# Conditioned token mixing, attention, grouped convolution and 4-bit feed-forward block

A Trainium2 kernel in raw Bass, and a series of changes to it. Each change is traced through the code, then its result is given.

The kernel handles the 64 sequences in 16 units of two 128-row tiles, and each engine runs its own unrolled program of 20 iterations by 16 slots, with the units in flight offset by one iteration per stage. The tensor engine transposes x, projects it to q, k and v, applies the per-sequence mixing matrices in `mix_t`, convolves, transposes back and does the final linear. The scalar engine evacuates PSUM and takes the exponentials, the vector engine does the attention arithmetic and the residual, gpsimd adds residual terms, and the sync queue moves data through `mixed_dram` and `x1_dram`. Buffers such as `prob`, `x1_p`, `x_c` and `p_conv` serve setup first and the main loop afterwards. Counting semaphores alone order the engines, so every wait must be met by work that is not queued behind it.

## The inputs

The reference program's inputs, by name, type and shape:

~~~text
x: float32 [64, 64, 1024]
cond_128: float32 [64, 128]
fside_S_0: float32 [64]
L0_cond_W0: float32 [128, 128]
L0_cond_b0: float32 [128]
L0_cond_W1: float32 [128, 128]
L0_cond_b1: float32 [128]
L0_cond_W2: float32 [128, 8]
L0_cond_b2: float32 [8]
L0_cond_weight: float32 [8, 64, 64, 1]
L0_cond_bias_k: float32 [8, 64]
L0_attn_Wq: float32 [1024, 32, 32]
L0_attn_bq: float32 [32, 32]
L0_attn_Wk: float32 [1024, 32, 1]
L0_attn_bk: float32 [32, 1]
L0_attn_Wv: float32 [1024, 32, 1]
L0_attn_bv: float32 [32, 1]
L0_cond2_weight: float32 [64, 16, 9]
L0_cond2_c_weight: float32 [64, 128]
L0_ffn_packed_weight: uint8 [512, 1024]
L0_ffn_scale: float32 []
L0_ffn_zero_point: float32 []
L0_ffn_bias: float32 [1024]
~~~

## The kernel

This version passes the check below.

~~~python
import concourse.bass as bass
from concourse import mybir
from contextlib import ExitStack
F32 = mybir.dt.float32
F32R = mybir.dt.float32r
I32 = mybir.dt.int32
U8 = mybir.dt.uint8
ALU = mybir.AluOpType
ACT = mybir.ActivationFunctionType
AX = mybir.AxisListType
P = 128
B, S, D = 64, 64, 1024
DH, NH = 32, 32
KE = 8
R = D // P
G, CG = 4, 16
TAPS, PAD = 9, 4
UB = 4
TU = 2
UT = UB * S
NU = B // UB
NT = NU * TU
SLOTS = 16
W3 = 3 * DH
COLS = 1 + G * UB * (P + 1)
HALF = D // 2
ZLIM = 1000.0
NX = 5
COLS_AT = {"cond": (0, B), "w0": (B, P), "w1": (B + P, P), "w2": (B + 2 * P, KE), "b0": (B + 2 * P + KE, 1),
           "b1": (B + 2 * P + KE + 1, 1), "cbias": (B + 2 * P + KE + 2, G), "part": (B + 2 * P + KE + 2 + G, 1)}
NCOLS = B + 2 * P + KE + 3 + G
ROW_AT = {"scale": 0, "zero": 1, "b2": 2, "bk": 2 + KE, "bv": 2 + KE + DH}
NROW = 2 + KE + 2 * DH
def block_program(nc, x, cols, row, mix_w, wq, bq, wkv, conv_w, ctx_w, packed_t, ffn_bias, out):
    ctx = ExitStack()
    with ctx:
        def sb(name, shape, dt=F32):
            return ctx.enter_context(nc.sbuf_tensor(name, shape, dt))
        def ps(name):
            return ctx.enter_context(nc.psum_tensor(name, [P, 512], F32))
        def sem(name):
            return ctx.enter_context(nc.semaphore(name))
        x_nat = sb("x_nat", [P, NX, TU, D])
        x_t = sb("x_t", [P, TU, R, P])
        x1_p = sb("x1_p", [P, TU, R, P])
        x_c = sb("x_c", [P, UB * G, P])
        w3 = sb("w3", [P, R, W3])
        z_sb = sb("z_sb", [P, TU, W3])
        qkv_bias = sb("qkv_bias", [P, TU, W3])
        qkv = sb("qkv", [P, TU, W3])
        prob = sb("prob", [P, TU, DH, DH])
        k_max = sb("k_max", [P, TU])
        k_min = sb("k_min", [P, TU])
        top = sb("top", [P, TU, DH])
        top2 = sb("top2", [P, TU, DH])
        den = sb("den", [P, TU, DH])
        rden = sb("rden", [P, TU, DH])
        num = sb("num", [P, TU, DH])
        o_sb = sb("o_sb", [P, TU, DH])
        c_in = sb("c_in", [P, 2, COLS], F32R)
        y_in = sb("y_in", [P, 2, COLS], F32R)
        c_hi, c_lo, y_hi, y_lo = c_in[:, 0, :], c_in[:, 1, :], y_in[:, 0, :], y_in[:, 1, :]
        u_sb = sb("u_sb", [P, 2, UB * P])
        u_hi = sb("u_hi", [P, 2, R, UT], F32R)
        u_lo = sb("u_lo", [P, 2, R, UT], F32R)
        w_ffn = sb("w_ffn", [P, R, D], F32R)
        cw_hi = sb("cw_hi", [P, 2, G, P], F32R)
        cw_lo = sb("cw_lo", [P, 2, G, P], F32R)
        mix_t = sb("mix_t", [P, NT, S])
        ffn_b = sb("ffn_b", [P, D])
        rest_hi = sb("rest_hi", [P, P], F32R)
        rest_lo = sb("rest_lo", [P, P], F32R)
        ident = sb("ident", [P, P])
        ones = sb("ones", [P, P])
        cols_sb = sb("cols_sb", [P, NCOLS])
        row_sb = sb("row_sb", [P, NROW])
        cond_sb, w0_sb, w1_sb, w2_sb, b0_sb, b1_sb, cbias_sb, part_sb = (
            cols_sb[:, at:at + n] for at, n in COLS_AT.values())
        sc = row_sb[:, 0:1]
        b2_sb = row_sb[0:B, ROW_AT["b2"]:ROW_AT["b2"] + KE]
        h_sb = sb("h_sb", [P, 2, B])
        att = sb("att", [B, 4, KE])
        att_s = sb("att_s", [B, 4])
        att_r = sb("att_r", [B, 3 * KE], F32R)
        att_t = sb("att_t", [3 * KE, B], F32R)
        mix_bias = sb("mix_bias", [P, NT])
        u_bias = sb("u_bias", [P, G, B])
        zp = sb("zp", [P, 5])
        zi = sb("zi", [P, 1], I32)
        flag = sb("flag", [1, 2], I32)
        bias3 = sb("bias3", [P, W3])
        col3 = sb("col3", [P, W3])
        cw = u_sb[:, :, :].rearrange("p y (g n) -> p y g n", g=G)
        def halves(t, rows):
            return t[rows, :, :, :].rearrange("p a b c -> p (a b c)")
        ew = slice(0, 3 * KE)
        mixw = halves(prob, ew), halves(x1_p, ew)
        mixw_hi = (u_hi[ew, 0, :, :].rearrange("k r t -> k (r t)"), u_hi[ew, 1, :, :].rearrange("k r t -> k (r t)"))
        mixw_r = (u_lo[ew, 0, :, :].rearrange("k r t -> k (r t)"), u_lo[ew, 1, :, :].rearrange("k r t -> k (r t)"))
        mixed = halves(prob, slice(0, B)), halves(x1_p, slice(0, B))
        packed = x_c[:, G:3 * G, :].rearrange("p n m -> p (n m)").bitcast(U8).rearrange("p (r n) -> p r n", n=HALF)
        low4 = x_nat[:, 4, 0, :].bitcast(U8).rearrange("p (r n) -> p r n", n=HALF)
        ctx_sb = x_c[:, 0:G, :]
        bq_tmp = ffn_b[:, :].rearrange("p (d h) -> p d h", h=NH)
        mixb_sb = qkv[0:2 * KE, :, :].rearrange("k t w -> k (t w)")[:, 0:P]
        p_z, p_sm, p_conv, p_ut = (ps(n) for n in ("p_z", "p_sm", "p_conv", "p_ut"))
        p_xt = [ps("p_xt0"), ps("p_xt1")]
        p_f = [ps("p_f0"), ps("p_f1")]
        p_mixed = [p_f[0], p_f[1], p_ut, p_z]
        mixed_dram = nc.dram_tensor("mixed_dram", [B, S * S], F32).ap()
        x1_dram = nc.dram_tensor("x1_dram", [B * S, R, P], F32).ap()
        s_small = sem("s_small")
        s_small2 = sem("s_small2")
        s_wq = [sem(f"s_wq{i}") for i in range(4)]
        s_wkv = sem("s_wkv")
        s_mw = [sem(f"s_mw{j}") for j in range(2)]
        s_pk = sem("s_pk")
        s_cw = sem("s_cw")
        s_x = [sem(f"s_xload{i}") for i in range(NX)]
        s_out = [sem(f"s_out{i}") for i in range(NX)]
        s_yd = [sem(f"s_yd{g}") for g in range(G)]
        s_pool0 = sem("s_pool0")
        s_pe0 = sem("s_pe0")
        s_act0 = sem("s_act0")
        s_mwh = sem("s_mwh")
        s_mwr = sem("s_mwr")
        s_att = sem("s_att")
        s_mixb = sem("s_mixb")
        s_zp = sem("s_zp")
        s_flag = sem("s_flag")
        s_rest = sem("s_rest")
        s_nib = sem("s_nib")
        s_col = sem("s_col")
        s_ub = sem("s_ub")
        s_mixed = sem("s_mixed")
        s_mixedc = sem("s_mixedc")
        s_mixedd = [sem(f"s_mixedd{n}") for n in range(2)]
        s_mixt = [sem(f"s_mixt{n}") for n in range(2)]
        s_bq = sem("s_bq")
        s_bqr = sem("s_bqr")
        s_ffb = sem("s_ffb")
        s_w3 = sem("s_w3")
        s_wf = sem("s_wf")
        s_xt = sem("s_xt")
        s_xtc = sem("s_xtc")
        s_z = sem("s_z")
        s_zc = sem("s_zc")
        s_mix = sem("s_mix")
        s_qb = sem("s_qb")
        s_qkv = sem("s_qkv")
        s_top = sem("s_top")
        s_score = sem("s_score")
        s_sub = sem("s_sub")
        s_exp = sem("s_exp")
        s_den = sem("s_den")
        s_pv = sem("s_pv")
        s_num = sem("s_num")
        s_rden = sem("s_rden")
        s_o = sem("s_o")
        s_x1 = sem("s_x1")
        s_x1p = sem("s_x1p")
        s_xb = sem("s_xb")
        s_x1s = [sem(f"s_x1s{t}") for t in range(TU)]
        s_xc = sem("s_xc")
        s_x2h = sem("s_x2h")
        s_x2l = sem("s_x2l")
        s_conv = sem("s_conv")
        s_u = sem("s_u")
        s_ut = sem("s_ut")
        s_uth = sem("s_uth")
        s_utl = sem("s_utl")
        s_f = sem("s_f")
        s_res = sem("s_res")
        block = ctx.enter_context(nc.Block())
        def xbuf(u):
            return x_nat[:, u % NX, :, :]
        def col(g, n):
            return 1 + (g * UB + n) * (P + 1)
        def runs(t, g):
            return t[:, col(g, 0):col(g, 0) + UB * (P + 1)].rearrange("p (n c) -> p n c", c=P + 1)[:, :, 0:P]
        def ut_view(t, u, g):
            v = t[:, u % 2, :, :].rearrange("p r (n c) -> p n r c", n=UB)
            return v[:, :, :, g * CG:(g + 1) * CG]
        N_SMALL, N_SMALL2 = 3, 1
        N_CW = 2 * R
        NI = NU + 4
        XT_SLOT = (0, 1, 2, 3)
        Z_SLOT = (4, 6)
        MIX_SLOT = (7, 8)
        TOP_SLOT = 8
        SCORE_SLOT = (9, 11)
        SUB_SLOT = (10, 12)
        EXP_SLOT = (11, 13)
        DEN_SLOT = (12, 14)
        PV_SLOT = (13, 15)
        NUM_SLOT = (15, 16)
        O_SLOT = (16, 17)
        X1_SLOT = (1, 2)
        X1P_SLOT = (3, 4)
        XC_SLOT = 5
        X2_SLOT = (10, 11, 13, 14)
        BIAS_SLOT = 4
        CONV_SLOT = (0, 3, 6, 9)
        UT_SLOT = (2, 5, 8, 11)
        FINISH_SLOT = (4, 8, 12)
        CONVERT_SLOT = (7, 15)
        AHEAD = 9
        XT_AHEAD = (9, 10, 12, 13)
        Z_AHEAD = (12, 14)
        EXP0_SLOT = (8, 11)
        X20_SLOT = (12, 13, 14, 15)
        X1P1_SLOT = (0, 1)
        XC1_SLOT = 2
        MIX2_SLOT = (0, 1)
        TOP2_SLOT = 1
        SCORE2_SLOT = (1, 2)
        SUB2_SLOT = (1, 2)
        EXP2_SLOT = (3, 4)
        CONV0_SLOT = (1, 2, 3, 4)
        UT0_SLOT = (3, 4, 5, 6)
        def conv_bank(c, g):
            return p_f[0] if c == 0 and g % 2 else p_conv
        def x1p_slots(b):
            return X1P1_SLOT if b == 1 else X1P_SLOT
        def mix_slots(a):
            return MIX2_SLOT if a == 2 else MIX_SLOT
        def x2_slots(b):
            return X20_SLOT if b == 0 else X2_SLOT
        def stage_a(i, slot):
            if slot >= AHEAD:
                return (i + 1, XT_AHEAD, Z_AHEAD) if i < 2 else (i, (), ())
            return (i, (), ()) if i in (1, 2) or i >= NU else (i, XT_SLOT, Z_SLOT)
        def stage_c(c):
            return ((), ()) if not 0 <= c < NU else (CONV0_SLOT, UT0_SLOT) if c == 0 else (CONV_SLOT, UT_SLOT)
        @block.sync
        def _(eng):
            def load_x(u):
                if u >= NX:
                    eng.wait_ge(s_out[u % NX], 32 * (u // NX))
                for t in range(TU):
                    row = (u * TU + t) * P
                    eng.dma_start(x_nat[:, u % NX, t, :], x[row:row + P, :]).then_inc(s_x[u % NX], 16)
            def load_first(u):
                eng.wait_ge(s_w3, u)
                load_x(u)
            def store(d, t):
                eng.wait_ge(s_res, 4 * d + 2 * t + 2)
                row = (d * TU + t) * P
                eng.dma_start(out[row:row + P, :], x_nat[:, d % NX, t, :]).then_inc(s_out[d % NX], 16)
            eng.dma_start(cols_sb[:, :], cols).then_inc(s_small, 16)
            eng.dma_start(row_sb[:, :], row.broadcast_to([P, NROW])).then_inc(s_small, 16)
            for j in range(2):
                eng.dma_start(mixw[j], mix_w[:, P + 2048 * j:P + 2048 * j + 2048]).then_inc(s_mw[j], 16)
            eng.dma_start(mixb_sb, mix_w[0:2 * KE, 0:P]).then_inc(s_small, 16)
            load_x(0)
            for c in range(4):
                eng.dma_start(x_nat[:, 1 + c, :, :], wq[:, 2 * c:2 * c + 2, :]).then_inc(s_wq[c], 16)
            parts = (0, B // 4), (B // 4, B)
            for j in range(2):
                eng.wait_ge(s_mixedc, 4 * (j + 1))
                b0, b1 = parts[0]
                eng.dma_start(mixed_dram[b0:b1, 2048 * j:2048 * j + 2048], mixed[j][b0:b1, :]).then_inc(s_mixedd[0], 16)
            b0, b1 = parts[1]
            for j in range(2):
                eng.dma_start(mixed_dram[b0:b1, 2048 * j:2048 * j + 2048], mixed[j][b0:b1, :]).then_inc(s_mixedd[1], 16)
            for n, (b0, b1) in enumerate(parts):
                eng.wait_ge(s_mixedd[n], 32)
                for h in range(2):
                    eng.dma_start(mix_t[h * S:h * S + S, b0 // 2:b1 // 2, :],
                                  mixed_dram[b0:b1, :].rearrange("(t h) (i s) -> h i t s", h=2, i=S)[h]).then_inc(s_mixt[n], 16)
                if n == 0:
                    load_first(1)
            load_first(2)
            eng.wait_ge(s_bqr, 1)
            eng.dma_start(ffn_b[:, :], ffn_bias.broadcast_to([P, D])).then_inc(s_ffb, 16)
            for i in range(NI):
                a, b, d = i, i - 1, i - 3
                for slot in range(SLOTS):
                    if slot == 2 and 0 <= d - 1 < NU:
                        store(d - 1, 1)
                    if slot == 2 and a >= 1 and 3 <= a + 1 < NU:
                        if a + 1 < NX:
                            eng.wait_ge(s_w3, a + 1)
                        if a + 1 == NX - 1:
                            eng.wait_ge(s_wf, 1)
                        load_x(a + 1)
                    if 0 <= b < NU and slot in x1p_slots(b):
                        t = x1p_slots(b).index(slot)
                        eng.wait_ge(s_x1p, TU * b + t + 1)
                        at = (b * TU + t) * P
                        eng.dma_start(x1_dram[at:at + P], x1_p[:, t, :, :]).then_inc(s_x1s[t], 16)
                    if 0 <= b < NU and slot == (XC1_SLOT if b == 1 else XC_SLOT):
                        for t in range(TU):
                            eng.wait_ge(s_x1s[t], 16 * (b + 1))
                        if b == 0:
                            eng.wait_ge(s_ub, 1)
                            eng.wait_ge(s_wf, 2)
                        if b:
                            eng.wait_ge(s_x2l, G * b)
                        for r in range(R):
                            eng.dma_start(x_c[r * CG:(r + 1) * CG, :, :],
                                          x1_dram[b * UT:(b + 1) * UT, r, :].rearrange("(n c) m -> c n m", c=CG)).then_inc(s_xc, 16)
                    if 0 <= b < NU and slot in x2_slots(b):
                        g = x2_slots(b).index(slot)
                        eng.wait_ge(s_x2h, G * b + g + 1)
                        eng.wait_ge(s_x2l, G * b + g + 1)
                        if b:
                            eng.wait_ge(s_conv, G * (b - 1) + g + 1)
                        c0, n = col(g, 0), UB * (P + 1) - 1
                        src, dst = c_in[:, :, :].bitcast(F32), y_in[:, :, :].bitcast(F32)
                        eng.dma_start(dst[0:64, :, c0:c0 + n], src[0:64, :, c0 + 1:c0 + 1 + n]).then_inc(s_yd[g], 16)
                        eng.dma_start(dst[64:P, :, c0:c0 + n], src[64:P, :, c0 - 1:c0 - 1 + n]).then_inc(s_yd[g], 16)
                    if 0 <= d < NU and slot == 9:
                        store(d, 0)
            for k in range(NX):
                eng.wait_ge(s_out[k], 32 * len(range(k, NU, NX)))
        @block.gpsimd
        def _(eng):
            eng.memset(ident[:, :], 0.0).then_inc(s_pool0, 1)
            eng.memset(u_sb[:, :, :], 0.0).then_inc(s_pool0, 1)
            eng.memset(ones[:, :], 1.0).then_inc(s_pool0, 1)
            eng.wait_ge(s_pool0, 3)
            eng.affine_select(out=ident[:, :], in_=ident[:, :], compare_op=ALU.not_equal, fill=1.0,
                              base=0, pattern=[[-1, P]], channel_multiplier=1).then_inc(s_pool0, 1)
            for t in (c_in, y_in):
                eng.memset(t[:, :, 0:COLS:P + 1].bitcast(F32), 0.0).then_inc(s_pool0, 1)
            for r in range(R):
                lo, hi = max(0, r - PAD), min(R - 1, r + PAD)
                eng.dma_start(cw[r * CG:(r + 1) * CG, 0, :, lo * CG:(hi + 1) * CG],
                              conv_w[:, :, (lo - r + PAD) * CG:(hi - r + PAD + 1) * CG]).then_inc(s_cw, 16)
                lo, hi, k = (r + PAD, R - 1, 0) if r < PAD else (0, r - PAD, 12 - r)
                eng.dma_start(cw[r * CG:(r + 1) * CG, 1, :, lo * CG:(hi + 1) * CG],
                              conv_w[:, :, k * CG:(k + hi - lo + 1) * CG]).then_inc(s_cw, 16)
            eng.wait_ge(s_cw, 16 * N_CW)
            eng.tensor_copy(cw_hi[:, :, :, :], cw).then_inc(s_pool0, 1)
            eng.wait_ge(s_pool0, 7)
            eng.tensor_tensor(cw_lo[:, :, :, :], cw, cw_hi[:, :, :, :].bitcast(F32), ALU.subtract).then_inc(s_pool0, 1)
            for i in range(NI):
                b = i - 1
                for slot in range(SLOTS):
                    if 0 <= b < NU and slot in X1_SLOT:
                        t = X1_SLOT.index(slot)
                        eng.wait_ge(s_o, TU * b + t + 1)
                        xv = xbuf(b)[:, t, :].rearrange("p (d h) -> p d h", h=NH)
                        eng.tensor_tensor(xv, xv, o_sb[:, t, :].unsqueeze(2).broadcast_to([P, DH, NH]), ALU.add).then_inc(s_x1, 1)
                    if 0 <= b < NU and slot == BIAS_SLOT:
                        if b == 0:
                            eng.wait_ge(s_ffb, 16)
                        eng.wait_ge(s_x1p, TU * (b + 1))
                        eng.tensor_tensor(xbuf(b), xbuf(b), ffn_b[:, :].unsqueeze(1).broadcast_to([P, TU, D]), ALU.add).then_inc(s_xb, 1)
                    if 0 <= b < NU and slot in x2_slots(b):
                        g = x2_slots(b).index(slot)
                        eng.wait_ge(s_x2h, G * b + g + 1)
                        eng.tensor_tensor(runs(c_lo, g), x_c[:, g::G, :], runs(c_hi, g).bitcast(F32), ALU.subtract).then_inc(s_x2l, 1)
        @block.scalar
        def _(eng):
            for n, bias in enumerate((b0_sb, b1_sb)):
                eng.wait_ge(s_pe0, n + 1)
                eng.activation(h_sb[:, n, :], p_sm[:, 64 * n:64 * n + 64], ACT.Gelu, bias=bias).then_inc(s_act0, 1)
            eng.wait_ge(s_att, 3)
            eng.activation(att[:, 1, :], att[:, 0, :], ACT.Exp, accum_out=att_s[:, 2:3]).then_inc(s_act0, 1)
            eng.dma_start(w3[:, :, DH:W3], wkv).then_inc(s_wkv, 16)
            eng.dma_start(bq_tmp, bq.broadcast_to([P, DH * NH]).rearrange("p (d h) -> p d h", h=NH)).then_inc(s_bq, 16)
            for c in range(8):
                eng.wait_ge(s_mixed, c + 1)
                eng.activation(mixed[c // 4][:, 512 * (c % 4):512 * (c % 4) + 512], p_mixed[c % 4][0:B, :], ACT.Copy).then_inc(s_mixedc, 1)
            eng.dma_start(packed, packed_t).then_inc(s_pk, 16)
            eng.dma_start(ctx_sb, ctx_w).then_inc(s_small2, 16)
            def convert_weights(half):
                eng.wait_ge(s_nib, half + 1)
                eng.activation(w_ffn[:, :, half:D:2], (low4, packed)[half], ACT.Identity, bias=zp[:, 4:5]).then_inc(s_wf, 1)
            def xt_copy(a, k):
                eng.wait_ge(s_xt, 4 * a + k + 1)
                t, r0 = k // 2, 4 * (k % 2)
                if a and k % 2 == 0:
                    eng.wait_ge(s_z, TU * (a - 1) + t + 1)
                eng.activation(x_t[:, t, r0:r0 + 4, :], p_xt[k % 2][:, :].rearrange("p (r t) -> p r t", t=P), ACT.Copy).then_inc(s_xtc, 1)
            def z_copy(a, t):
                eng.wait_ge(s_z, TU * a + t + 1)
                if a:
                    eng.wait_ge(s_mix, TU * (a - 1) + t + 1)
                eng.activation(z_sb[:, t, :], p_z[:, 0:W3], ACT.Copy).then_inc(s_zc, 1)
            def x1_permute(b, t):
                eng.wait_ge(s_x1, TU * b + t + 1)
                if b:
                    eng.wait_ge(s_x1s[t], 16 * b)
                eng.activation(x1_p[:, t, :, :], xbuf(b)[:, t, :].rearrange("p (m r) -> p r m", r=R), ACT.Copy).then_inc(s_x1p, 1)
            def x2_hi(b, g):
                eng.wait_ge(s_xc, 16 * R * (b + 1))
                if b:
                    eng.wait_ge(s_conv, G * (b - 1) + g + 1)
                eng.activation(runs(c_hi, g), x_c[:, g::G, :], ACT.Copy).then_inc(s_x2h, 1)
            def ut_hi(c, g):
                eng.wait_ge(s_ut, G * c + g + 1)
                if c >= 2:
                    eng.wait_ge(s_f, 4 * (c - 1))
                eng.activation(ut_view(u_hi, c, g),
                               p_ut[:, :].rearrange("p (n r c) -> p n r c", n=UB, r=R), ACT.Copy).then_inc(s_uth, 1)
            def u_copy(c, g):
                eng.wait_ge(s_conv, G * c + g + 1)
                if c or g >= 2:
                    eng.wait_ge(s_ut, G * c + g - 1)
                elif g == 0:
                    eng.wait_ge(s_ub, 1)
                for n in range(UB):
                    ins = eng.activation(u_sb[:, g % 2, n * P:(n + 1) * P], conv_bank(c, g)[:, n * P:(n + 1) * P], ACT.Identity,
                                         bias=u_bias[:, g, UB * c + n:UB * c + n + 1], scale=sc)
                ins.then_inc(s_u, 1)
            for i in range(NI):
                a, b, c = i, i - 1, i - 2
                for slot in range(SLOTS):
                    (xa, xt_slots, z_slots), (conv_slots, ut_slots) = stage_a(i, slot), stage_c(c)
                    if slot in conv_slots:
                        u_copy(c, conv_slots.index(slot))
                    if slot in xt_slots:
                        xt_copy(xa, xt_slots.index(slot))
                    if slot in ut_slots:
                        ut_hi(c, ut_slots.index(slot))
                    if 0 <= b < NU and slot in x2_slots(b):
                        x2_hi(b, x2_slots(b).index(slot))
                    if 0 <= b < NU and slot in x1p_slots(b):
                        x1_permute(b, x1p_slots(b).index(slot))
                    if slot in z_slots:
                        z_copy(xa, z_slots.index(slot))
                    exp_slots = EXP_SLOT if a > 2 else EXP2_SLOT if a == 2 else EXP0_SLOT
                    if a < NU and slot in exp_slots:
                        t = exp_slots.index(slot)
                        eng.wait_ge(s_sub, TU * a + t + 1)
                        flat = prob[:, t, :, :].rearrange("p d e -> p (d e)")
                        eng.activation(flat, flat, ACT.Exp, scale=float(DH) ** -0.5).then_inc(s_exp, 1)
                    if i == 0 and slot in CONVERT_SLOT:
                        convert_weights(CONVERT_SLOT.index(slot))
        @block.vector
        def _(eng):
            def chunk_sum(c):
                eng.wait_ge(s_wq[c], 16)
                eng.tensor_reduce(w3[:, 2 * c:2 * c + 2, 0:DH],
                                  x_nat[:, 1 + c, :, :].rearrange("p t (d h) -> p t d h", h=NH), AX.X, ALU.add).then_inc(s_w3, 1)
            for j in range(2):
                eng.wait_ge(s_mw[j], 16)
                eng.tensor_copy(mixw_hi[j], mixw[j]).then_inc(s_mwh, 1)
            eng.wait_ge(s_small, 16 * N_SMALL)
            for j in range(2):
                eng.wait_ge(s_mwh, j + 1)
                eng.scalar_tensor_tensor(out=mixw_r[j], in0=mixw_hi[j].bitcast(F32), scalar=part_sb[ew, :], in1=mixw[j],
                                         op0=ALU.mult, op1=ALU.add).then_inc(s_mwr, 1)
            eng.wait_ge(s_pe0, 3)
            eng.tensor_tensor(att[:, 0, :], p_sm[0:B, 128:128 + KE], b2_sb, ALU.add).then_inc(s_att, 1)
            eng.wait_ge(s_att, 1)
            eng.tensor_reduce(att_s[:, 0:1], att[:, 0, :], AX.X, ALU.max).then_inc(s_att, 1)
            eng.wait_ge(s_att, 2)
            eng.tensor_scalar(att[:, 0, :], att[:, 0, :], att_s[:, 0:1], None, ALU.subtract).then_inc(s_att, 1)
            eng.wait_ge(s_act0, 3)
            eng.reciprocal(att_s[:, 3:4], att_s[:, 2:3]).then_inc(s_att, 1)
            eng.wait_ge(s_att, 4)
            eng.tensor_scalar(att[:, 2, :], att[:, 1, :], att_s[:, 3:4], None, ALU.mult).then_inc(s_att, 1)
            eng.wait_ge(s_att, 5)
            for n in (0, 2):
                eng.tensor_copy(att_r[:, n * KE:n * KE + KE], att[:, 2, :]).then_inc(s_att, 1)
            eng.wait_ge(s_att, 6)
            eng.tensor_tensor(att_r[:, KE:2 * KE], att[:, 2, :], att_r[:, 0:KE].bitcast(F32), ALU.subtract).then_inc(s_att, 1)
            eng.wait_ge(s_pe0, 4)
            eng.tensor_copy(att_t[:, :], p_sm[0:3 * KE, 192:192 + B]).then_inc(s_att, 1)
            eng.wait_ge(s_pe0, 5)
            for h in range(2):
                eng.tensor_copy(mix_bias[h * S:h * S + S, :], p_sm[h * S:h * S + S, 256 + h:256 + B:2]).then_inc(s_mixb, 1)
            zero = row_sb[:, ROW_AT["zero"]:ROW_AT["zero"] + 1]
            eng.tensor_scalar(zp[:, 1:2], zero, ZLIM, -ZLIM, ALU.min, ALU.max).then_inc(s_zp, 1)
            eng.wait_ge(s_zp, 1)
            eng.tensor_copy(zi[:, :], zp[:, 1:2]).then_inc(s_zp, 1)
            eng.wait_ge(s_zp, 2)
            eng.tensor_copy(zp[:, 2:3], zi[:, :]).then_inc(s_zp, 1)
            eng.wait_ge(s_zp, 3)
            eng.tensor_tensor(zp[:, 3:4], zp[:, 2:3], zero, ALU.subtract).then_inc(s_zp, 1)
            eng.tensor_scalar(zp[:, 4:5], zp[:, 2:3], -1.0, None, ALU.mult).then_inc(s_zp, 1)
            eng.wait_ge(s_zp, 4)
            rest = zp[:, 3:4].broadcast_to([P, P])
            eng.tensor_scalar(flag[0:1, 0:1], zp[0:1, 3:4], 0.0, None, ALU.not_equal).then_inc(s_flag, 1)
            eng.tensor_copy(rest_hi[:, :], rest).then_inc(s_rest, 1)
            eng.wait_ge(s_rest, 1)
            eng.tensor_tensor(rest_lo[:, :], rest, rest_hi[:, :].bitcast(F32), ALU.subtract).then_inc(s_rest, 1)
            for c in range(4):
                chunk_sum(c)
            eng.wait_ge(s_bq, 16)
            eng.tensor_reduce(bias3[:, 0:DH], bq_tmp, AX.X, ALU.add).then_inc(s_bqr, 1)
            eng.tensor_copy(bias3[:, DH:W3], row_sb[:, ROW_AT["bk"]:ROW_AT["bk"] + 2 * DH]).then_inc(s_bqr, 1)
            eng.wait_ge(s_pk, 16)
            eng.wait_ge(s_w3, 4)
            eng.tensor_scalar(low4, packed, 15, None, ALU.bitwise_and).then_inc(s_nib, 1)
            eng.wait_ge(s_nib, 1)
            eng.tensor_scalar(packed, packed, 4, None, ALU.logical_shift_right).then_inc(s_nib, 1)
            eng.wait_ge(s_pe0, 6)
            eng.tensor_copy(col3[:, :], p_sm[:, 320:320 + W3]).then_inc(s_col, 1)
            def bias_of_u():
                eng.wait_ge(s_pe0, 7)
                for g in range(G):
                    ins = eng.tensor_scalar(u_bias[:, g, :], p_conv[:, B * g:B * g + B], cbias_sb[:, g:g + 1], sc, ALU.add, ALU.mult)
                ins.then_inc(s_ub, 1)
            def softmax_top(a):
                q, k = qkv[:, :, 0:DH], qkv[:, :, DH:2 * DH]
                eng.wait_ge(s_qkv, a + 1)
                for dst, op in ((k_max, ALU.max), (k_min, ALU.min)):
                    eng.tensor_reduce(dst[:, :], k, AX.X, op).then_inc(s_top, 1)
                for n, (dst, src) in enumerate(((top, k_max), (top2, k_min))):
                    eng.wait_ge(s_top, 5 * a + n + 1)
                    eng.tensor_tensor(dst[:, :, :], q, src[:, :].unsqueeze(2).broadcast_to([P, TU, DH]), ALU.mult).then_inc(s_top, 1)
                eng.wait_ge(s_top, 5 * a + 4)
                eng.tensor_tensor(top[:, :, :], top[:, :, :], top2[:, :, :], ALU.max).then_inc(s_top, 1)
            def down(v):
                return v.unsqueeze(2).broadcast_to([P, DH, DH])
            def along(v):
                return v.unsqueeze(1).broadcast_to([P, DH, DH])
            def score(a, t):
                if a == 0:
                    eng.wait_ge(s_mixedd[1], 32)
                eng.tensor_tensor(prob[:, t, :, :], down(qkv[:, t, 0:DH]), along(qkv[:, t, DH:2 * DH]), ALU.mult).then_inc(s_score, 1)
            def subtract(a, t):
                eng.wait_ge(s_score, TU * a + t + 1)
                eng.wait_ge(s_top, 5 * a + 5)
                eng.tensor_tensor(prob[:, t, :, :], prob[:, t, :, :], down(top[:, t, :]), ALU.subtract).then_inc(s_sub, 1)
            def sum_exp(a, t):
                eng.wait_ge(s_exp, TU * a + t + 1)
                eng.tensor_reduce(den[:, t, :], prob[:, t, :, :], AX.X, ALU.add).then_inc(s_den, 1)
            def times_v(a, t):
                eng.wait_ge(s_den, TU * a + t + 1)
                eng.tensor_tensor(prob[:, t, :, :], prob[:, t, :, :], along(qkv[:, t, 2 * DH:]), ALU.mult).then_inc(s_pv, 1)
            def sum_v(b, t):
                eng.wait_ge(s_pv, TU * b + t + 1)
                eng.tensor_reduce(num[:, t, :], prob[:, t, :, :], AX.X, ALU.add).then_inc(s_num, 1)
            def divide(b, t):
                eng.wait_ge(s_den, TU * b + t + 1)
                eng.reciprocal(rden[:, t, :], den[:, t, :]).then_inc(s_rden, 1)
                eng.wait_ge(s_num, TU * b + t + 1)
                eng.wait_ge(s_rden, TU * b + t + 1)
                if b:
                    eng.wait_ge(s_x1, TU * (b - 1) + t + 1)
                eng.tensor_tensor(o_sb[:, t, :], num[:, t, :], rden[:, t, :], ALU.mult).then_inc(s_o, 1)
            def finish(d, f):
                t, j = f // 2, f % 2
                eng.wait_ge(s_f, 4 * d + f + 1)
                if f == 0:
                    eng.wait_ge(s_xb, d + 1)
                part = x_nat[:, d % NX, t, j * HALF:(j + 1) * HALF]
                eng.tensor_tensor(part, p_f[f % 2][:, :], part, ALU.add).then_inc(s_res, 1)
            for i in range(NI):
                a, b, c, d = i, i - 1, i - 2, i - 3
                for slot in range(SLOTS):
                    if slot == 0 and 0 <= d - 1 < NU:
                        finish(d - 1, 3)
                    if slot in FINISH_SLOT and 0 <= d < NU:
                        finish(d, FINISH_SLOT.index(slot))
                    ut_slots = stage_c(c)[1]
                    if slot in ut_slots:
                        g = ut_slots.index(slot)
                        eng.wait_ge(s_uth, G * c + g + 1)
                        eng.tensor_tensor(ut_view(u_lo, c, g), p_ut[:, :].rearrange("p (n r c) -> p n r c", n=UB, r=R),
                                          ut_view(u_hi, c, g).bitcast(F32), ALU.subtract).then_inc(s_utl, 1)
                    for u, at in ((a, slot), (b, slot + SLOTS)):
                        if 0 <= u < NU and at in NUM_SLOT:
                            sum_v(u, NUM_SLOT.index(at))
                        if 0 <= u < NU and at in O_SLOT:
                            divide(u, O_SLOT.index(at))
                    if a < NU and slot == (TOP2_SLOT if a == 2 else TOP_SLOT):
                        if a == 0:
                            eng.wait_ge(s_col, 1)
                            eng.wait_ge(s_bqr, 2)
                        for t in range(TU):
                            eng.scalar_tensor_tensor(out=qkv_bias[:, t, :], in0=col3[:, :], scalar=mix_bias[:, TU * a + t:TU * a + t + 1],
                                                     in1=bias3[:, :], op0=ALU.mult, op1=ALU.add).then_inc(s_qb, 1)
                        eng.wait_ge(s_qb, TU * (a + 1))
                        eng.wait_ge(s_mix, TU * (a + 1))
                        eng.tensor_tensor(qkv[:, :, :], p_sm[:, 0:TU * W3].rearrange("p (t w) -> p t w", t=TU),
                                          qkv_bias[:, :, :], ALU.add).then_inc(s_qkv, 1)
                        softmax_top(a)
                    if a < NU:
                        for at, what in ((SCORE2_SLOT if a == 2 else SCORE_SLOT, score), (SUB2_SLOT if a == 2 else SUB_SLOT, subtract),
                                         (DEN_SLOT, sum_exp), (PV_SLOT, times_v)):
                            if slot in at:
                                what(a, at.index(slot))
                    if i == 0 and slot == SLOTS - 1:
                        bias_of_u()
        @block.tensor
        def _(eng):
            mm = eng.matmul
            def transpose_x(a, k):
                if k == 0:
                    eng.wait_ge(s_x[a % NX], 32 * (a // NX + 1))
                if a or k >= 2:
                    eng.wait_ge(s_xtc, 4 * a + k - 1)
                t, r0 = k // 2, 4 * (k % 2)
                for r in range(4):
                    last = eng.transpose(p_xt[k % 2][:, r * P:(r + 1) * P], x_nat[:, a % NX, t, r0 + r:D:R], ident[:, :])
                last.then_inc(s_xt, 1)
            def project(a, t):
                if a == 0 and t == 0:
                    eng.wait_ge(s_w3, 4)
                    eng.wait_ge(s_wkv, 16)
                eng.wait_ge(s_xtc, 4 * a + 2 * t + 2)
                if a or t:
                    eng.wait_ge(s_zc, TU * a + t)
                else:
                    eng.wait_ge(s_mixedc, 8)
                for r in range(R):
                    last = mm(p_z[:, 0:W3], x_t[:, t, r, :], w3[:, r, :], start=(r == 0), stop=(r == R - 1))
                last.then_inc(s_z, 1)
            def mix(a, t):
                if t == 0:
                    if a == 0:
                        eng.wait_ge(s_mixt[0], 32)
                        eng.wait_ge(s_col, 1)
                    else:
                        eng.wait_ge(s_qkv, a)
                if a == NU // 4 and t == 0:
                    eng.wait_ge(s_mixt[1], 32)
                eng.wait_ge(s_zc, TU * a + t + 1)
                for h in range(2):
                    rows = slice(h * S, h * S + S)
                    last = mm(p_sm[rows, W3 * t:W3 * t + W3], mix_t[rows, TU * a + t, :], z_sb[rows, t, :], start=True, stop=True)
                last.then_inc(s_mix, 1)
            def conv(c, g):
                if c == 0 and g == 0:
                    eng.wait_ge(s_pool0, 8)
                before = G * c + g - (1 if c == 0 else 0)
                if before > 0:
                    eng.wait_ge(s_u, before)
                eng.wait_ge(s_x2l, G * c + g + 1)
                n = 0
                for k, (hi, lo) in enumerate(((c_hi, c_lo), (y_hi, y_lo))):
                    if k == 1:
                        eng.wait_ge(s_yd[g], 32 * (c + 1))
                    for w, src in ((cw_hi, hi), (cw_hi, lo), (cw_lo, hi)):
                        last = mm(conv_bank(c, g)[:, :], w[:, k, g, :], runs(src, g), start=(n == 0), stop=(n == 5))
                        n += 1
                last.then_inc(s_conv, 1)
            def transpose_u(c, g):
                eng.wait_ge(s_u, G * c + g + 1)
                if c or g:
                    eng.wait_ge(s_utl, G * c + g)
                for n in range(UB):
                    last = eng.transpose(p_ut[:, n * P:(n + 1) * P], u_sb[:, g % 2, n * P:(n + 1) * P], ident[:, :])
                last.then_inc(s_ut, 1)
            def linear(d, slot):
                f, q = slot // 4, slot % 4
                t, j = f // 2, f % 2
                if q == 0:
                    if f == 0:
                        if d == 0:
                            eng.wait_ge(s_wf, 2)
                        eng.wait_ge(s_utl, G * (d + 1))
                    if d or f >= 2:
                        eng.wait_ge(s_res, 4 * d + f - 1)
                if q == 3:
                    with eng.If(inexact != 0):
                        for r in range(R):
                            for u in (u_hi, u_lo):
                                for w in (rest_hi, rest_lo):
                                    mm(p_f[f % 2][:, :], u[:, d % 2, r, t * P:(t + 1) * P],
                                       w[:, :].unsqueeze(1).broadcast_to([P, HALF // P, P]), start=False, stop=False)
                for r in (2 * q, 2 * q + 1):
                    for u in (u_hi, u_lo):
                        last = mm(p_f[f % 2][:, :], u[:, d % 2, r, t * P:(t + 1) * P], w_ffn[:, r, j * HALF:(j + 1) * HALF],
                                  start=(r == 0 and u is u_hi), stop=(r == R - 1 and u is u_lo))
                if q == 3:
                    last.then_inc(s_f, 1)
            eng.wait_ge(s_small, 16 * N_SMALL)
            mm(p_sm[:, 0:B], w0_sb, cond_sb, start=True, stop=True).then_inc(s_pe0, 1)
            eng.wait_ge(s_act0, 1)
            mm(p_sm[:, B:2 * B], w1_sb, h_sb[:, 0, :], start=True, stop=True).then_inc(s_pe0, 1)
            eng.wait_ge(s_act0, 2)
            mm(p_sm[0:B, 128:128 + KE], h_sb[:, 1, :], w2_sb, start=True, stop=True).then_inc(s_pe0, 1)
            eng.wait_ge(s_att, 8)
            eng.wait_ge(s_pool0, 4)
            eng.transpose(p_sm[0:3 * KE, 192:192 + B], att_r[:, :].bitcast(F32), ident[0:B, 0:B]).then_inc(s_pe0, 1)
            eng.wait_ge(s_att, 9)
            mm(p_sm[:, 256:256 + B], mixb_sb, att_t[0:2 * KE, :].bitcast(F32), start=True, stop=True).then_inc(s_pe0, 1)
            for c in range(8):
                if c % 4 == 0:
                    eng.wait_ge(s_mwr, c // 4 + 1)
                if c >= 4:
                    eng.wait_ge(s_mixedc, c - 3)
                mm(p_mixed[c % 4][0:B, :], att_t[:, :], mixw_r[c // 4][:, 512 * (c % 4):512 * (c % 4) + 512],
                   start=True, stop=True).then_inc(s_mixed, 1)
            for k in range(4):
                transpose_x(0, k)
            project(0, 0)
            eng.wait_ge(s_mixb, 2)
            for r in range(R):
                last = mm(p_sm[:, 320:320 + W3], ones[:, :], w3[:, r, :], start=(r == 0), stop=(r == R - 1))
            last.then_inc(s_pe0, 1)
            project(0, 1)
            eng.wait_ge(s_flag, 1)
            inexact = eng.value_load(flag[0:1, 0:1], min_val=0, max_val=1)
            def context_bias():
                eng.wait_ge(s_small2, 16 * N_SMALL2)
                for g in range(G):
                    last = mm(p_conv[:, B * g:B * g + B], ctx_sb[:, g, :], cond_sb, start=True, stop=True)
                last.then_inc(s_pe0, 1)
            for i in range(NI):
                a, c, d = i, i - 2, i - 3
                for slot in range(SLOTS):
                    if 0 <= d < NU:
                        linear(d, slot)
                    (xa, xt_slots, z_slots), (conv_slots, ut_slots) = stage_a(i, slot), stage_c(c)
                    if xa and slot in xt_slots:
                        transpose_x(xa, xt_slots.index(slot))
                    if slot in ut_slots:
                        transpose_u(c, ut_slots.index(slot))
                    if xa and slot in z_slots:
                        project(xa, z_slots.index(slot))
                    if slot in conv_slots:
                        conv(c, conv_slots.index(slot))
                    if a < NU and slot in mix_slots(a):
                        mix(a, mix_slots(a).index(slot))
                        if a == 0 and slot == mix_slots(a)[-1]:
                            context_bias()
def kernel(**inputs):
    import numpy as np
    from concourse import bacc
    from concourse.bass_utils import run_bass_kernel_spmd
    def arr(name):
        return np.asarray(inputs[name])
    conv_w = arr("L0_cond2_weight").reshape(G, CG, CG, TAPS).transpose(2, 0, 3, 1)[:, :, ::-1, :]
    ctx_w = arr("L0_cond2_c_weight").T.reshape(P, G, 1, CG)
    part = np.where(np.arange(P) < 2 * KE, 0, -1).astype(np.float32).reshape(P, 1)
    arrays = {
        "x": arr("x").reshape(B * S, D),
        "cols": np.concatenate([arr("cond_128").T, arr("L0_cond_W0"), arr("L0_cond_W1"), arr("L0_cond_W2"),
                                arr("L0_cond_b0").reshape(P, 1), arr("L0_cond_b1").reshape(P, 1),
                                np.tile(arr("fside_S_0").reshape(G, CG).T, (R, 1)), part], axis=1),
        "row": np.concatenate([arr("L0_ffn_scale").reshape(1), arr("L0_ffn_zero_point").reshape(1), arr("L0_cond_b2"),
                               arr("L0_attn_bk").reshape(DH), arr("L0_attn_bv").reshape(DH)]).reshape(1, NROW),
        "mix_w": np.tile(np.concatenate([arr("L0_cond_bias_k"), arr("L0_cond_bias_k"),
                                         arr("L0_cond_weight").reshape(KE, S, S).transpose(0, 2, 1).reshape(KE, S * S)], axis=1), (3, 1)),
        "wq": arr("L0_attn_Wq").reshape(P, R, DH * NH), "bq": arr("L0_attn_bq").reshape(1, DH * NH),
        "wkv": np.concatenate([arr("L0_attn_Wk").reshape(P, R, DH), arr("L0_attn_Wv").reshape(P, R, DH)], axis=2),
        "conv_w": conv_w.reshape(CG, G, TAPS * CG),
        "ctx_w": np.broadcast_to(ctx_w, (P, G, R, CG)).reshape(P, G, P),
        "packed_t": arr("L0_ffn_packed_weight").T.reshape(P, R, HALF),
        "ffn_bias": arr("L0_ffn_bias").reshape(1, D),
    }
    nc = bacc.Bacc("TRN2", target_bir_lowering=False, num_devices=1)
    args = {}
    for name, a in arrays.items():
        arrays[name] = a = np.ascontiguousarray(a)
        args[name] = nc.dram_tensor(name + "_in", a.shape, mybir.dt.from_np(a.dtype), kind="ExternalInput").ap()
    args["out"] = nc.dram_tensor("out_0", (B * S, D), F32, kind="ExternalOutput").ap()
    block_program(nc, **args)
    r = run_bass_kernel_spmd(nc, [{name + "_in": a for name, a in arrays.items()}], core_ids=[0])
    return r.results[0]["out_0"].reshape(B, S, D)
~~~

## The check

Each version is built for the chip and then run in the instruction-level simulator with its race detector on. The run must end, and the outputs must be finite and agree with the reference within bounds. A version can fail by a data race (a PSUM bank conflict among them), a semaphore race, a deadlock, NaN or inf, wrong values, a read of memory that it has not written, or a refusal by the build. The simulator fills memory that was never written with NaN and refuses most reads of bytes that still belong to an earlier tile.

## Change 1, to the kernel above

~~~diff
--- before.py
+++ after.py
@@ -134,8 +134,8 @@
         s_ub = sem("s_ub")
         s_mixed = sem("s_mixed")
         s_mixedc = sem("s_mixedc")
-        s_mixedd = [sem(f"s_mixedd{n}") for n in range(2)]
-        s_mixt = [sem(f"s_mixt{n}") for n in range(2)]
+        s_mixedd = sem("s_mixedd")
+        s_mixt = sem("s_mixt")
         s_bq = sem("s_bq")
         s_bqr = sem("s_bqr")
         s_ffb = sem("s_ffb")
@@ -240,9 +240,6 @@
                 for t in range(TU):
                     row = (u * TU + t) * P
                     eng.dma_start(x_nat[:, u % NX, t, :], x[row:row + P, :]).then_inc(s_x[u % NX], 16)
-            def load_first(u):
-                eng.wait_ge(s_w3, u)
-                load_x(u)
             def store(d, t):
                 eng.wait_ge(s_res, 4 * d + 2 * t + 2)
                 row = (d * TU + t) * P
@@ -255,22 +252,16 @@
             load_x(0)
             for c in range(4):
                 eng.dma_start(x_nat[:, 1 + c, :, :], wq[:, 2 * c:2 * c + 2, :]).then_inc(s_wq[c], 16)
-            parts = (0, B // 4), (B // 4, B)
-            for j in range(2):
+            for j, src in enumerate(mixed):
                 eng.wait_ge(s_mixedc, 4 * (j + 1))
-                b0, b1 = parts[0]
-                eng.dma_start(mixed_dram[b0:b1, 2048 * j:2048 * j + 2048], mixed[j][b0:b1, :]).then_inc(s_mixedd[0], 16)
-            b0, b1 = parts[1]
-            for j in range(2):
-                eng.dma_start(mixed_dram[b0:b1, 2048 * j:2048 * j + 2048], mixed[j][b0:b1, :]).then_inc(s_mixedd[1], 16)
-            for n, (b0, b1) in enumerate(parts):
-                eng.wait_ge(s_mixedd[n], 32)
-                for h in range(2):
-                    eng.dma_start(mix_t[h * S:h * S + S, b0 // 2:b1 // 2, :],
-                                  mixed_dram[b0:b1, :].rearrange("(t h) (i s) -> h i t s", h=2, i=S)[h]).then_inc(s_mixt[n], 16)
-                if n == 0:
-                    load_first(1)
-            load_first(2)
+                eng.dma_start(mixed_dram[:, 2048 * j:2048 * j + 2048], src).then_inc(s_mixedd, 16)
+            eng.wait_ge(s_mixedd, 32)
+            for h in range(2):
+                eng.dma_start(mix_t[h * S:h * S + S, :, :],
+                              mixed_dram.rearrange("(t h) (i s) -> h i t s", h=2, i=S)[h]).then_inc(s_mixt, 16)
+            for u in (1, 2):
+                eng.wait_ge(s_w3, u)
+                load_x(u)
             eng.wait_ge(s_bqr, 1)
             eng.dma_start(ffn_b[:, :], ffn_bias.broadcast_to([P, D])).then_inc(s_ffb, 16)
             for i in range(NI):
@@ -361,11 +352,11 @@
             eng.activation(att[:, 1, :], att[:, 0, :], ACT.Exp, accum_out=att_s[:, 2:3]).then_inc(s_act0, 1)
             eng.dma_start(w3[:, :, DH:W3], wkv).then_inc(s_wkv, 16)
             eng.dma_start(bq_tmp, bq.broadcast_to([P, DH * NH]).rearrange("p (d h) -> p d h", h=NH)).then_inc(s_bq, 16)
+            eng.dma_start(ctx_sb, ctx_w).then_inc(s_small2, 16)
+            eng.dma_start(packed, packed_t).then_inc(s_pk, 16)
             for c in range(8):
                 eng.wait_ge(s_mixed, c + 1)
                 eng.activation(mixed[c // 4][:, 512 * (c % 4):512 * (c % 4) + 512], p_mixed[c % 4][0:B, :], ACT.Copy).then_inc(s_mixedc, 1)
-            eng.dma_start(packed, packed_t).then_inc(s_pk, 16)
-            eng.dma_start(ctx_sb, ctx_w).then_inc(s_small2, 16)
             def convert_weights(half):
                 eng.wait_ge(s_nib, half + 1)
                 eng.activation(w_ffn[:, :, half:D:2], (low4, packed)[half], ACT.Identity, bias=zp[:, 4:5]).then_inc(s_wf, 1)
@@ -511,8 +502,6 @@
             def along(v):
                 return v.unsqueeze(1).broadcast_to([P, DH, DH])
             def score(a, t):
-                if a == 0:
-                    eng.wait_ge(s_mixedd[1], 32)
                 eng.tensor_tensor(prob[:, t, :, :], down(qkv[:, t, 0:DH]), along(qkv[:, t, DH:2 * DH]), ALU.mult).then_inc(s_score, 1)
             def subtract(a, t):
                 eng.wait_ge(s_score, TU * a + t + 1)
@@ -606,12 +595,10 @@
             def mix(a, t):
                 if t == 0:
                     if a == 0:
-                        eng.wait_ge(s_mixt[0], 32)
+                        eng.wait_ge(s_mixt, 32)
                         eng.wait_ge(s_col, 1)
                     else:
                         eng.wait_ge(s_qkv, a)
-                if a == NU // 4 and t == 0:
-                    eng.wait_ge(s_mixt[1], 32)
                 eng.wait_ge(s_zc, TU * a + t + 1)
                 for h in range(2):
                     rows = slice(h * S, h * S + S)
@@ -682,19 +669,18 @@
                    start=True, stop=True).then_inc(s_mixed, 1)
             for k in range(4):
                 transpose_x(0, k)
-            project(0, 0)
+            for t in range(TU):
+                project(0, t)
             eng.wait_ge(s_mixb, 2)
             for r in range(R):
                 last = mm(p_sm[:, 320:320 + W3], ones[:, :], w3[:, r, :], start=(r == 0), stop=(r == R - 1))
             last.then_inc(s_pe0, 1)
-            project(0, 1)
+            eng.wait_ge(s_small2, 16 * N_SMALL2)
+            for g in range(G):
+                last = mm(p_conv[:, B * g:B * g + B], ctx_sb[:, g, :], cond_sb, start=True, stop=True)
+            last.then_inc(s_pe0, 1)
             eng.wait_ge(s_flag, 1)
             inexact = eng.value_load(flag[0:1, 0:1], min_val=0, max_val=1)
-            def context_bias():
-                eng.wait_ge(s_small2, 16 * N_SMALL2)
-                for g in range(G):
-                    last = mm(p_conv[:, B * g:B * g + B], ctx_sb[:, g, :], cond_sb, start=True, stop=True)
-                last.then_inc(s_pe0, 1)
             for i in range(NI):
                 a, c, d = i, i - 2, i - 3
                 for slot in range(SLOTS):
@@ -711,8 +697,6 @@
                         conv(c, conv_slots.index(slot))
                     if a < NU and slot in mix_slots(a):
                         mix(a, mix_slots(a).index(slot))
-                        if a == 0 and slot == mix_slots(a)[-1]:
-                            context_bias()
 def kernel(**inputs):
     import numpy as np
     from concourse import bacc
~~~

The mixed_dram round trip becomes one pass on s_mixedd and s_mixt, the ctx_sb and packed loads move ahead of the mixed copies, and the second project and the context-bias matmuls run before the loop. Two things are to be checked: whether the stores reading mixed from prob finish before score(0, t) writes prob, and whether p_conv keeps the context bias until bias_of_u has read it.

Both stores issue on the sync queue and add 16 each to `s_mixedd`. That queue then runs `eng.wait_ge(s_mixedd, 32)` before it issues the two loads of `mix_t`, which add 16 each to `s_mixt`. mix(0, 0) runs `eng.wait_ge(s_mixt, 32)`, and mix(0, 1) behind it brings `s_mix` to 2. The vector engine waits for that 2 at `TOP_SLOT` 8, and score(0, 0) is queued at slot 9. Every write of `prob` by score follows the full 32.

The context matmuls fill columns 0 to 255 of `p_conv`, and the last raises `s_pe0` to 7, the count bias_of_u waits for. The next writer of `p_conv` is conv(0, 0) at i = 2. It needs `s_x2l` 1, which needs `s_x2h` 1, which needs 128 on `s_xc`. The sync engine issues those eight loads after `eng.wait_ge(s_ub, 1)`, and `s_ub` rises with bias_of_u's last read.

The earlier project(0, 1) needs `s_xtc` 4, from xt_copy(0, 3) at scalar slot 3, and `s_zc` 1, from z_copy(0, 0) at slot 4, which waits for `s_z` 1. The tensor engine reaches its loop.

Verdict: it passes the check.

Result: the version passed the check.

## Change 2, on top of change 1

~~~diff
--- before.py
+++ after.py
@@ -240,6 +240,9 @@
                 for t in range(TU):
                     row = (u * TU + t) * P
                     eng.dma_start(x_nat[:, u % NX, t, :], x[row:row + P, :]).then_inc(s_x[u % NX], 16)
+            def load_first(u):
+                eng.wait_ge(s_w3, u)
+                load_x(u)
             def store(d, t):
                 eng.wait_ge(s_res, 4 * d + 2 * t + 2)
                 row = (d * TU + t) * P
@@ -275,12 +278,12 @@
                         if a + 1 == NX - 1:
                             eng.wait_ge(s_wf, 1)
                         load_x(a + 1)
-                    if 0 <= b < NU and slot in x1p_slots(b):
-                        t = x1p_slots(b).index(slot)
+                    if 0 <= b < NU and slot in X1P_SLOT:
+                        t = X1P_SLOT.index(slot)
                         eng.wait_ge(s_x1p, TU * b + t + 1)
                         at = (b * TU + t) * P
                         eng.dma_start(x1_dram[at:at + P], x1_p[:, t, :, :]).then_inc(s_x1s[t], 16)
-                    if 0 <= b < NU and slot == (XC1_SLOT if b == 1 else XC_SLOT):
+                    if 0 <= b < NU and slot == XC_SLOT:
                         for t in range(TU):
                             eng.wait_ge(s_x1s[t], 16 * (b + 1))
                         if b == 0:
@@ -409,11 +412,11 @@
                         ut_hi(c, ut_slots.index(slot))
                     if 0 <= b < NU and slot in x2_slots(b):
                         x2_hi(b, x2_slots(b).index(slot))
-                    if 0 <= b < NU and slot in x1p_slots(b):
-                        x1_permute(b, x1p_slots(b).index(slot))
+                    if 0 <= b < NU and slot in X1P_SLOT:
+                        x1_permute(b, X1P_SLOT.index(slot))
                     if slot in z_slots:
                         z_copy(xa, z_slots.index(slot))
-                    exp_slots = EXP_SLOT if a > 2 else EXP2_SLOT if a == 2 else EXP0_SLOT
+                    exp_slots = EXP_SLOT if a > 1 else EXP0_SLOT
                     if a < NU and slot in exp_slots:
                         t = exp_slots.index(slot)
                         eng.wait_ge(s_sub, TU * a + t + 1)
@@ -544,12 +547,7 @@
                         eng.wait_ge(s_uth, G * c + g + 1)
                         eng.tensor_tensor(ut_view(u_lo, c, g), p_ut[:, :].rearrange("p (n r c) -> p n r c", n=UB, r=R),
                                           ut_view(u_hi, c, g).bitcast(F32), ALU.subtract).then_inc(s_utl, 1)
-                    for u, at in ((a, slot), (b, slot + SLOTS)):
-                        if 0 <= u < NU and at in NUM_SLOT:
-                            sum_v(u, NUM_SLOT.index(at))
-                        if 0 <= u < NU and at in O_SLOT:
-                            divide(u, O_SLOT.index(at))
-                    if a < NU and slot == (TOP2_SLOT if a == 2 else TOP_SLOT):
+                    if a < NU and slot == TOP_SLOT:
                         if a == 0:
                             eng.wait_ge(s_col, 1)
                             eng.wait_ge(s_bqr, 2)
@@ -562,10 +560,14 @@
                                           qkv_bias[:, :, :], ALU.add).then_inc(s_qkv, 1)
                         softmax_top(a)
                     if a < NU:
-                        for at, what in ((SCORE2_SLOT if a == 2 else SCORE_SLOT, score), (SUB2_SLOT if a == 2 else SUB_SLOT, subtract),
-                                         (DEN_SLOT, sum_exp), (PV_SLOT, times_v)):
+                        for at, what in ((SCORE_SLOT, score), (SUB_SLOT, subtract), (DEN_SLOT, sum_exp), (PV_SLOT, times_v)):
                             if slot in at:
                                 what(a, at.index(slot))
+                    for u, at in ((a, slot), (b, slot + SLOTS)):
+                        if 0 <= u < NU and at in NUM_SLOT:
+                            sum_v(u, NUM_SLOT.index(at))
+                        if 0 <= u < NU and at in O_SLOT:
+                            divide(u, O_SLOT.index(at))
                     if i == 0 and slot == SLOTS - 1:
                         bias_of_u()
         @block.tensor
@@ -695,8 +697,8 @@
                         project(xa, z_slots.index(slot))
                     if slot in conv_slots:
                         conv(c, conv_slots.index(slot))
-                    if a < NU and slot in mix_slots(a):
-                        mix(a, mix_slots(a).index(slot))
+                    if a < NU and slot in MIX_SLOT:
+                        mix(a, MIX_SLOT.index(slot))
 def kernel(**inputs):
     import numpy as np
     from concourse import bacc
~~~

Units that had their own early slots for mix, top, score, subtract, exp and x1_permute now use the common slots, and sum_v and divide are issued later within a slot. Two things are to be checked: whether each exp wait on s_sub is met by work not queued behind it, and whether sum_v has read prob[:, t] before the next unit's score overwrites it.

The vector queue issues subtract(a, 0) at slot 10 and subtract(a, 1) at slot 12. Exp sits on the scalar queue at slots 8 and 11 for units 0 and 1, and at 11 and 13 afterwards. The subtracts need `s_mix` 2a + 2, hence `s_zc` 2a + 2. z_copy supplies it at slots 4 and 6 of iteration a, or at 12 and 14 of the iteration before for units 1 and 2, always ahead of exp. In slot 12 the tuple lists `(SUB_SLOT, subtract)` before `(DEN_SLOT, sum_exp)`, so subtract(a, 1) stands behind no wait on an exp of unit a. Each ut_hi the vector needs by slot 11 also precedes exp in the scalar program. No exp waits on work behind it.

`NUM_SLOT` is (15, 16), so sum_v(a, 0) issues at slot 15 and sum_v(a, 1) at slot 0 of iteration a + 1. On the same queue divide(a, 0) and divide(a, 1) wait, at slots 0 and 1, for `s_num` 2a + 1 and 2a + 2. score for unit a + 1 comes at slots 9 and 11, behind both completed reads.

Verdict: it passes the check.

Result: the version passed the check.

## Change 3, on top of change 1

~~~diff
--- before.py
+++ after.py
@@ -669,8 +669,7 @@
                    start=True, stop=True).then_inc(s_mixed, 1)
             for k in range(4):
                 transpose_x(0, k)
-            for t in range(TU):
-                project(0, t)
+            project(0, 0)
             eng.wait_ge(s_mixb, 2)
             for r in range(R):
                 last = mm(p_sm[:, 320:320 + W3], ones[:, :], w3[:, r, :], start=(r == 0), stop=(r == R - 1))
~~~

The loop that called project for both tiles of the first unit before the main loop is replaced by the single call project(0, 0). Two things are to be checked: whether s_z reaches the count z_copy(0, 1) waits for without work queued behind mix(0, 1), and whether z_sb[:, 1, :] holds the first unit's projection when mix(0, 1) reads it.

project(0, 0) raises `s_z` to 1. In the loop a projection is issued under `if xa and slot in z_slots:`, and at i = 0 stage_a returns xa = 0 for every slot below 9. The next increment of `s_z` is project(1, 0) at slot 12, from `Z_AHEAD`. On the scalar queue z_copy(0, 0) at slot 4 passes with `s_z` 1, and z_copy(0, 1) at slot 6 waits for 2.

On the tensor queue mix(0, 0) at slot 7 needs `s_zc` 1 and passes, bringing `s_mix` to 1. mix(0, 1) at slot 8 needs `s_zc` 2, which only z_copy(0, 1) can supply. That copy needs `s_z` 2, whose producer stands at slot 12 behind mix(0, 1). The circle is closed, and the vector engine stays at slot 8 waiting for `s_mix` 2.

For `z_sb[:, 1, :]`, the only matmuls over unit 0's `x_t[:, 1, r, :]` were project(0, 1). An `s_z` of 2 from project(1, 0) would hand the copy unit 1's tile instead. The circle stops the engines before that wrong read.

Verdict: it deadlocks.

Result: the version deadlocked.

~~~text
DeadlockException: Deadlock detected!
simulate(): machine quiescent with 25 timeline(s) still parked — deadlock:
  core 0 I-1039: parked on SemWait { wait: SyncWait { sync_type: semaphore, id: 149, ant_name: Some("s_z"), wait_mode: sem_ge_imm, wait_value: Some(2), wait_reg: None }, receive_overhead_ns: 8 }
  core 0 I-1041: parked on DeviceAcquire { device: Engine { engine: Activation, component: WAIT_STAGE }, role: OTHER, parts: DeviceParts { mask: 65535, mode: 0 } }
  core 0 I-1043: parked on DeviceAcquire { device: Engine { engine: Activation, component: WAIT_STAGE }, role: OTHER, parts: DeviceParts { mask: 65535, mode: 0 } }
  core 0 I-1045: parked on DeviceAcquire { device: Engine { engine: Activation, component: WAIT_STAGE }, role: OTHER, parts: DeviceParts { mask: 65535, mode: 0 } }
[cut]
~~~

## Change 4, on top of change 1

~~~diff
--- before.py
+++ after.py
@@ -212,12 +212,12 @@
         X1P1_SLOT = (0, 1)
         XC1_SLOT = 2
         MIX2_SLOT = (0, 1)
-        TOP2_SLOT = 1
-        SCORE2_SLOT = (1, 2)
-        SUB2_SLOT = (1, 2)
+        TOP2_SLOT = 2
+        SCORE2_SLOT = (2, 3)
+        SUB2_SLOT = (2, 3)
         EXP2_SLOT = (3, 4)
         CONV0_SLOT = (1, 2, 3, 4)
-        UT0_SLOT = (3, 4, 5, 6)
+        UT0_SLOT = (4, 5, 6, 7)
         def conv_bank(c, g):
             return p_f[0] if c == 0 and g % 2 else p_conv
         def x1p_slots(b):
@@ -544,11 +544,6 @@
                         eng.wait_ge(s_uth, G * c + g + 1)
                         eng.tensor_tensor(ut_view(u_lo, c, g), p_ut[:, :].rearrange("p (n r c) -> p n r c", n=UB, r=R),
                                           ut_view(u_hi, c, g).bitcast(F32), ALU.subtract).then_inc(s_utl, 1)
-                    for u, at in ((a, slot), (b, slot + SLOTS)):
-                        if 0 <= u < NU and at in NUM_SLOT:
-                            sum_v(u, NUM_SLOT.index(at))
-                        if 0 <= u < NU and at in O_SLOT:
-                            divide(u, O_SLOT.index(at))
                     if a < NU and slot == (TOP2_SLOT if a == 2 else TOP_SLOT):
                         if a == 0:
                             eng.wait_ge(s_col, 1)
@@ -566,6 +561,11 @@
                                          (DEN_SLOT, sum_exp), (PV_SLOT, times_v)):
                             if slot in at:
                                 what(a, at.index(slot))
+                    for u, at in ((a, slot), (b, slot + SLOTS)):
+                        if 0 <= u < NU and at in NUM_SLOT:
+                            sum_v(u, NUM_SLOT.index(at))
+                        if 0 <= u < NU and at in O_SLOT:
+                            divide(u, O_SLOT.index(at))
                     if i == 0 and slot == SLOTS - 1:
                         bias_of_u()
         @block.tensor
~~~

For the third unit, top, score and subtract move one slot later, the first convolution's UT0_SLOT entries do likewise, and sum_v and divide are issued after the score work of a slot. Two things are to be checked: whether the s_ut wait in u_copy(0, 3) is met without a ut_hi queued behind it, and whether sum_v(1, t) has read prob before score(2, t) overwrites it.

At i = 2 the scalar program issues u_copy(0, 2) at slot 3 and u_copy(0, 3) at slot 4, from `CONV0_SLOT = (1, 2, 3, 4)`. `UT0_SLOT = (4, 5, 6, 7)` puts ut_hi(0, 0) at slot 4 too, and within a slot the scalar loop tests `if slot in conv_slots:` before `if slot in ut_slots:`. So u_copy(0, 3) stands ahead of ut_hi(0, 0), and it runs `eng.wait_ge(s_ut, G * c + g - 1)`, a wait for 2.

transpose_u(0, 0), at tensor slot 4, needs only `s_u` 1 and brings `s_ut` to 1. transpose_u(0, 1), at slot 5, waits for `s_utl` 1. The vector engine supplies that at slot 4 after `s_uth` 1, which ut_hi(0, 0) supplies, behind u_copy(0, 3). So `s_ut` stays at 1, `s_uth` and `s_utl` at 0, and three engines wait in a ring.

The prob reuse is in order: sum_v(1, 0) issues at slot 15 of i = 1 and sum_v(1, 1) at slot 0 of i = 2. The divides wait for `s_num` 3 and 4 at slots 0 and 1, ahead of score(2, t) at slots 2 and 3.

Verdict: it deadlocks.

Result: the version deadlocked.

~~~text
DeadlockException: Deadlock detected!
simulate(): machine quiescent with 45 timeline(s) still parked — deadlock:
  core 0 I-1123: parked on SemWait { wait: SyncWait { sync_type: semaphore, id: 173, ant_name: Some("s_ut"), wait_mode: sem_ge_imm, wait_value: Some(2), wait_reg: None }, receive_overhead_ns: 8 }
  core 0 I-1124: parked on DeviceAcquire { device: Engine { engine: Activation, component: WAIT_STAGE }, role: OTHER, parts: DeviceParts { mask: 65535, mode: 0 } }
  core 0 I-1125: parked on DeviceAcquire { device: Engine { engine: Activation, component: WAIT_STAGE }, role: OTHER, parts: DeviceParts { mask: 65535, mode: 0 } }
  core 0 I-1126: parked on DeviceAcquire { device: Engine { engine: Activation, component: WAIT_STAGE }, role: OTHER, parts: DeviceParts { mask: 65535, mode: 0 } }
[cut]
~~~
